# A change to a kernel

A Trainium2 kernel in Tile for eight cores. Each change is traced through the code before it is run; then its result is given, and at the end why.

## The reference

~~~python
import numpy as np
import jax
import jax.numpy as jnp
def _softmax(x, axis=-1):
    return jax.nn.softmax(x, axis=axis)
def _gelu(x):
    return jax.nn.gelu(x, approximate=True)
def _silu(x):
    return jax.nn.silu(x)
def _sigmoid(x):
    return jax.nn.sigmoid(x)
def _layernorm(x, axis=-1, eps=1e-05):
    m = jnp.mean(x, axis=axis, keepdims=True)
    v = jnp.var(x, axis=axis, keepdims=True)
    return (x - m) / jnp.sqrt(v + eps)
def _scatter_add(tgt, idx, src, axis=0):
    return tgt.at[idx].add(src)
def _segment_sum(src, seg, n):
    return jax.ops.segment_sum(src, seg, n)
kernel_name = 'mk_seq_preln_d1_jaxref_r4_d991a8'
def setup_float32(seed: int=0):
    np.random.seed(seed)
    _w = jnp.asarray
    def _L0_attn_setup():
        import jax, jax.numpy as jnp
        import numpy as np
        D_MODEL = 256
        N_HEADS = 16
        D_K = D_MODEL // N_HEADS
        THETA = 10000.0
        def _rope(x, pos):
            half = D_K // 2
            inv_freq = THETA ** (-jnp.arange(0, half, dtype=jnp.float32) * 2.0 / D_K)
            ang = pos[:, None].astype(jnp.float32) * inv_freq[None, :]
            cos, sin = (jnp.cos(ang), jnp.sin(ang))
            x1, x2 = (x[..., 0::2], x[..., 1::2])
            r1 = x1 * cos - x2 * sin
            r2 = x1 * sin + x2 * cos
            out = jnp.stack([r1, r2], axis=-1).reshape(x.shape)
            return out
        key = jax.random.key(0)
        ks = jax.random.split(key, 5)
        b, s = (4, 512)
        sc = 1.0 / np.sqrt(D_MODEL)
        return {'x': jax.random.normal(ks[0], (b, s, D_MODEL), dtype=jnp.float32), 'Wq': jax.random.normal(ks[1], (D_MODEL, D_MODEL), dtype=jnp.float32) * sc, 'Wk': jax.random.normal(ks[2], (D_MODEL, D_MODEL), dtype=jnp.float32) * sc, 'Wv': jax.random.normal(ks[3], (D_MODEL, D_MODEL), dtype=jnp.float32) * sc, 'Wo': jax.random.normal(ks[4], (D_MODEL, D_MODEL), dtype=jnp.float32) * sc}
    _L0_attn_in = _L0_attn_setup()
    def _L0_ffn_setup():
        import jax, jax.numpy as jnp
        import numpy as np
        INT8_MAX = 127.0
        def _absmax_scale(x, axes):
            amax = jnp.max(jnp.abs(x), axis=axes, keepdims=True)
            return jnp.maximum(amax, 1e-12) / INT8_MAX
        key = jax.random.key(0)
        k1, k2 = jax.random.split(key)
        lhs = jax.random.normal(k1, (4, 2048, 256), dtype=jnp.float32)
        rhs = jax.random.normal(k2, (256, 256), dtype=jnp.float32)
        return {'lhs': lhs, 'rhs': rhs}
    _L0_ffn_in = _L0_ffn_setup()
    _d = {'L0_attn_x': _L0_attn_in['x'], 'L0_attn_Wq': _L0_attn_in['Wq'], 'L0_attn_Wk': _L0_attn_in['Wk'], 'L0_attn_Wv': _L0_attn_in['Wv'], 'L0_attn_Wo': _L0_attn_in['Wo'], 'L0_ffn_rhs': _L0_ffn_in['rhs']}
    _x0 = _d['L0_attn_x']
    _d['L0_attn_x'] = jax.random.normal(jax.random.fold_in(jax.random.key(0), 1), (8, 1024, 256), dtype=_x0.dtype)
    del _x0
    return _d
def reference_float32(L0_attn_x, L0_attn_Wq, L0_attn_Wk, L0_attn_Wv, L0_attn_Wo, L0_ffn_rhs):
    def _L0_attn_ref(x, Wq, Wk, Wv, Wo):
        import jax, jax.numpy as jnp
        import numpy as np
        D_MODEL = 256
        N_HEADS = 16
        D_K = D_MODEL // N_HEADS
        THETA = 10000.0
        def _rope(x, pos):
            half = D_K // 2
            inv_freq = THETA ** (-jnp.arange(0, half, dtype=jnp.float32) * 2.0 / D_K)
            ang = pos[:, None].astype(jnp.float32) * inv_freq[None, :]
            cos, sin = (jnp.cos(ang), jnp.sin(ang))
            x1, x2 = (x[..., 0::2], x[..., 1::2])
            r1 = x1 * cos - x2 * sin
            r2 = x1 * sin + x2 * cos
            out = jnp.stack([r1, r2], axis=-1).reshape(x.shape)
            return out
        b, s, _ = x.shape
        pos = jnp.arange(s)
        def split_heads(t):
            return t.reshape(b, s, N_HEADS, D_K).transpose(0, 2, 1, 3).reshape(b * N_HEADS, s, D_K)
        q = split_heads(x @ Wq.T)
        k = split_heads(x @ Wk.T)
        v = split_heads(x @ Wv.T)
        q = _rope(q, pos)
        k = _rope(k, pos)
        score = jnp.einsum('bqd,bkd->bqk', q, k)
        causal = jnp.tril(jnp.ones((s, s), dtype=bool))
        score = jnp.where(causal[None], score, -jnp.inf)
        attn = jax.nn.softmax(score / jnp.sqrt(jnp.float32(D_K)), axis=-1)
        out = jnp.einsum('bqk,bkd->bqd', attn, v)
        out = out.reshape(b, N_HEADS, s, D_K).transpose(0, 2, 1, 3).reshape(b, s, D_MODEL)
        return out @ Wo.T
    def _L0_ffn_ref(lhs, rhs):
        import jax, jax.numpy as jnp
        import numpy as np
        INT8_MAX = 127.0
        def _absmax_scale(x, axes):
            amax = jnp.max(jnp.abs(x), axis=axes, keepdims=True)
            return jnp.maximum(amax, 1e-12) / INT8_MAX
        lhs_scale = _absmax_scale(lhs, (2,))
        rhs_scale = _absmax_scale(rhs, (0,))
        q_lhs = jnp.clip(jnp.round(lhs / lhs_scale), -INT8_MAX, INT8_MAX).astype(jnp.int8)
        q_rhs = jnp.clip(jnp.round(rhs / rhs_scale), -INT8_MAX, INT8_MAX).astype(jnp.int8)
        acc = jax.lax.dot_general(q_lhs, q_rhs, (((2,), (0,)), ((), ())), preferred_element_type=jnp.int32)
        return acc.astype(jnp.float32) * lhs_scale * rhs_scale
    x = L0_attn_x
    x = x + _L0_attn_ref(_layernorm(x, axis=-1), L0_attn_Wq, L0_attn_Wk, L0_attn_Wv, L0_attn_Wo)
    x = x + _L0_ffn_ref(_layernorm(x, axis=-1), L0_ffn_rhs)
    return x
_drawn_inputs = setup_float32
def setup_float32(seed=0):
    import zlib
    import numpy as np
    out = dict(_drawn_inputs(seed))
    spreads = {}
    factors = {}
    for name, (base, spread) in spreads.items():
        noise = np.random.default_rng([zlib.crc32(name.encode()), seed]).standard_normal(out[name].shape)
        drawn = base * np.exp(spread * noise) if base else spread * noise
        out[name] = jnp.asarray(drawn.astype(out[name].dtype))
    for name, factor in factors.items():
        out[name] = (out[name] * factor).astype(out[name].dtype)
    return out
def setup_inputs():
    return {k: jnp.asarray(v).astype(jnp.bfloat16) for k, v in setup_float32(0).items()}
def reference(**inputs):
    out = reference_float32(**{k: v.astype(jnp.float32) for k, v in inputs.items()})
    return jax.tree.map(lambda v: v.astype(jnp.bfloat16), out)
~~~

## The kernel

This version passes the check below. Lines that stand in the diff are not repeated here, as marked.

~~~python
import ml_dtypes
import numpy as np
import concourse.bass as bass
from concourse import mybir
from concourse.libnrt import PhysicalAddress, get_dma_mask_from_physical, logical_to_physical_core_id
BF = mybir.dt.bfloat16
F32 = mybir.dt.float32
ACTF = mybir.ActivationFunctionType
ALU = mybir.AluOpType
AX = mybir.AxisListType
ENG = mybir.EngineType
S = 1024
D = 256
H = 16
DK = 16
MAGIC = 12582912.0
def input_shard_spec():
    return {"L0_attn_x": (("core_a", "core_b", "hbm"), None, None)}
def _consts():
    sel = np.zeros((128, 256), np.float32)
    for h in range(8):
        for r in range(16):
            col = (h // 4) * 128 + 32 * (h % 4) + r
            sel[16 * h + r, col] = 1.0
            if r % 2 == 0:
                sel[16 * h + r + 1, col + 16] = -1.0
            else:
                sel[16 * h + r - 1, col + 16] = 1.0
    mdup = np.zeros((128, 128), np.float32)
    for i in range(4):
        for r in range(16):
            for a in (0, 16):
                for b in (0, 16):
                    mdup[32 * i + a + r, 32 * i + b + r] = 1.0
    ident = np.eye(128, dtype=np.float32)
    half = DK // 2
    inv = (10000.0 ** (-np.arange(half, dtype=np.float32) * np.float32(2.0) / np.float32(DK))).astype(np.float32)
    ang = np.arange(S, dtype=np.float32)[:, None] * inv[None, :]
    cos, sin = np.cos(ang), np.sin(ang)
    tab = np.zeros((128, S), np.float32)
    for i in range(4):
        for r in range(16):
            tab[32 * i + r] = cos[:, r // 2]
            tab[32 * i + 16 + r] = sin[:, r // 2]
    c1 = np.concatenate([sel, mdup, ident], 1).astype(ml_dtypes.bfloat16)
    return c1, tab.astype(ml_dtypes.bfloat16)
def kernel(tc, ins, outs):
    nc = tc.nc
    x = ins["L0_attn_x"]
    out = outs[0]
    c1_np, tab_np = _consts()
    c1_d = nc.inline_tensor(c1_np, name="c1const")
    tab_d = nc.inline_tensor(tab_np, name="ropetab")
    from contextlib import ExitStack
# ... lines 55 to 90 stand in the diff
            for hf in range(2):
# ... lines 92 to 101 stand in the diff
                for rt in range(2):
# ... lines 103 to 151 stand in the diff
            ps = psM.tile([128, 2, 2, 128], BF, name="ps", tag="M")
            for ct in range(2):
                for dt in range(2):
                    nc.tensor.transpose(ps[:, ct, dt, :], rhs[:, dt, ct * 128:(ct + 1) * 128], ident)
            rt = T([128, 2, 256], F32, "rhsT")
            nc.vector.tensor_copy(out=rt[:], in_=ps[:].rearrange("p a b c -> p a (b c)"))
            am = T([128, 2], F32, "rham")
            nc.vector.tensor_reduce(out=am[:], in_=rt[:], axis=AX.X, op=ALU.max, apply_absolute_value=True)
            sc = T([128, 2], F32, "rhsc")
            nc.vector.tensor_scalar(out=sc[:], in0=am[:], scalar1=1e-12, scalar2=1.0 / 127.0, op0=ALU.max, op1=ALU.mult)
            inv = T([128, 2], F32, "rhinv")
            nc.vector.reciprocal(out=inv[:], in_=sc[:])
            qt = T([128, 2, 256], F32, "rhq")
            qb = T([128, 2, 256], BF, "rhqb")
# ... lines 166 to 286 stand in the diff
                node = arm.node_id_4
                phys0 = logical_to_physical_core_id(base, node)
                if r:
                    pa = PhysicalAddress.from_phys(phys0, node_id=node)
                    cc.remote_dma(land[c][:, r, :, :], obs[c][:], remote_sem=cc.sems[c], pid=pa.pnc, routing_id=pa.rid, dma_engine_mask=get_dma_mask_from_physical(arm.pa.phys, phys0))
                else:
                    if c == 0:
# ... lines 294 to 317 stand in the diff
~~~

## The check

Each version is built for the chip and then run in the instruction-level simulator with its race detector on. The run must end, and the outputs must be finite and agree with the reference within bounds. A version can fail by a data race, a semaphore race, a deadlock, NaN or inf, wrong values, a read of memory that it has not written, or a refusal by the build. The simulator fills memory that was never written with NaN and refuses most reads of bytes that still belong to an earlier tile. Tile gives a tile its slot at its first write; tiles of one tag take their slots in the order in which the code first writes them, while other ready work may be reordered; a deadlock over slots is found when the kernel is built. The race detector takes semaphore waits and drains, with what follows from them, as order. Queue order serves between TensorE's matmuls and transposes, except in the row-tile case below; on another engine it does not order a compute instruction's write after an earlier compute instruction's read, whatever the distance. It also counts as data races, when nothing orders them, two engines on one PSUM bank and 32-partition quadrant, reads included; two matmuls from different row tiles of one tiling mode into one bank and quadrant; and two Pool instructions in which different Q7 cores both read or both write the same 16 partitions, the cores being counted from each operand's start partition. A wait on an engine's compute instruction covers its earlier compute instructions. Most reads of SBUF or PSUM bytes last written under another tensor's name are refused, padding included.

## Change 1, to the kernel above

~~~diff
--- before.py
+++ after.py
@@ -55,36 +55,50 @@
     with ExitStack() as st:
         cp = st.enter_context(tc.sbuf_pool(name="consts", bufs=1))
         wk = st.enter_context(tc.sbuf_pool(name="work", bufs=2))
-        pp = st.enter_context(tc.sbuf_pool(name="probs", bufs=6))
+        pp = st.enter_context(tc.sbuf_pool(name="probs", bufs=10))
         psS = st.enter_context(tc.psum_pool(name="psS", bufs=3))
         psA = st.enter_context(tc.psum_pool(name="psA", bufs=1))
         psM = st.enter_context(tc.psum_pool(name="psM", bufs=1))
         dp = st.enter_context(tc.tile_pool(name="dram", bufs=1, space=bass.MemoryType.DRAM))
         def T(shape, dt, name):
             return cp.tile(shape, dt, name=name)
-        xs = [T([128, 4, D], BF, f"x{t}") for t in range(2)]
+        xs = [T([128, 2, D], BF, f"x{t}") for t in range(4)]
         c1 = T([128, 512], BF, "c1")
         tab = T([128, S], BF, "tab")
+        rhs = T([128, 2, D], BF, "rhs")
+        W = {n: T([128, 2, D], BF, n) for n in ("Wq", "Wk", "Wv", "Wo")}
         xf = x[:, :, :].flatten_outer_dims()
-        for t in range(2):
-            nc.sync.dma_start(out=xs[t][:], in_=xf[t * 512:(t + 1) * 512, :].rearrange("(t p) d -> p t d", p=128))
-            if t == 0:
-                nc.sync.dma_start(out=c1[:], in_=c1_d[:, :])
-        W = {}
-        for n in ("Wq", "Wk", "Wv", "Wo"):
-            W[n] = T([128, 2, D], BF, n)
-            nc.scalar.dma_start(out=W[n][:], in_=ins["L0_attn_" + n][:, :].rearrange("(t p) d -> p t d", p=128))
-        nc.sync.dma_start(out=tab[:], in_=tab_d[:, :])
-        rhs = T([128, 2, D], BF, "rhs")
-        nc.sync.dma_start(out=rhs[:], in_=ins["L0_ffn_rhs"][:, :].rearrange("(t p) d -> p t d", p=128))
+        def loadx(eng, t):
+            eng.dma_start(out=xs[t][:], in_=xf[t * 256:(t + 1) * 256, :].rearrange("(t p) d -> p t d", p=128))
+        def loadw(eng, dst, src):
+            eng.dma_start(out=dst[:], in_=src[:, :].rearrange("(t p) d -> p t d", p=128))
+        loadx(nc.sync, 0)
+        loadw(nc.scalar, W["Wq"], ins["L0_attn_Wq"])
+        nc.sync.dma_start(out=c1[:], in_=c1_d[:, :])
+        loadw(nc.scalar, W["Wk"], ins["L0_attn_Wk"])
+        nc.sync.dma_start(out=tab[:, 0:512], in_=tab_d[:, 0:512])
+        loadx(nc.sync, 1)
+        loadw(nc.sync, W["Wv"], ins["L0_attn_Wv"])
+        nc.sync.dma_start(out=tab[:, 512:], in_=tab_d[:, 512:])
+        loadx(nc.sync, 2)
+        loadx(nc.sync, 3)
+        loadw(nc.sync, W["Wo"], ins["L0_attn_Wo"])
+        loadw(nc.sync, rhs, ins["L0_ffn_rhs"])
         sel = c1[:, 0:256]
         mdup = c1[:, 256:384]
         ident = c1[:, 384:512]
+        warm = T([128, 512], BF, "warm")
+        nc.vector.memset(warm[:], 0.0)
         mhalf = T([128, 4], F32, "mhalf")
         nc.gpsimd.memset(mhalf[:], -0.5)
-        vaug = [T([128, 4, H, 32], BF, f"vaug{t}") for t in range(2)]
-        for t in range(2):
+        actw = T([128, 1], BF, "actw")
+        nc.scalar.activation(out=actw[:], in_=warm[:, 0:1], func=ACTF.Exp)
+        vaug = [T([128, 2, H, 32], BF, f"vaug{t}") for t in range(4)]
+        for t in range(4):
             nc.gpsimd.memset(vaug[t][:, :, :, 16:32], 1.0)
+        wps = psM.tile([128, 512], F32, name="wps", tag="M")
+        for _ in range(8):
+            nc.tensor.matmul(wps[:], lhsT=warm[:, 0:128], rhs=warm[:], start=True, stop=True)
         wT = {}
         for n in ("Wq", "Wk"):
             ps = psS.tile([128, 2, 512], F32, name="ps", tag="S")
@@ -92,10 +106,7 @@
                 for rt in range(2):
                     nc.tensor.matmul(ps[:, hf, rt * 256:(rt + 1) * 256], lhsT=W[n][:, rt, hf * 128:(hf + 1) * 128], rhs=sel, start=True, stop=True)
             wT[n] = T([128, 2, 512], BF, n + "T")
-            if n == "Wq":
-                nc.scalar.copy(out=wT[n][:], in_=ps[:])
-            else:
-                nc.vector.tensor_copy(out=wT[n][:], in_=ps[:])
+            nc.scalar.copy(out=wT[n][:], in_=ps[:])
         def prep_plain(n):
             ps = psM.tile([128, 2, 2, 128], BF, name="ps", tag="M")
             for hf in range(2):
@@ -103,49 +114,56 @@
                     nc.tensor.transpose(ps[:, hf, rt, :], W[n][:, rt, hf * 128:(hf + 1) * 128], ident)
             wT[n] = T([128, 2, 256], BF, n + "T")
             nc.vector.tensor_copy(out=wT[n][:], in_=ps[:].rearrange("p a b c -> p a (b c)"))
-        qe = [[T([128, 2, 512], BF, f"qe{g}{t}") for t in range(2)] for g in range(4)]
-        ks = [[T([128, 512], BF, f"ks{g}{t}") for t in range(2)] for g in range(4)]
-        xTs = [T([128, 2, 512], BF, f"xT{t}") for t in range(2)]
-        def prologue(th):
-            stats = wk.tile([128, 4, 6], F32, name="stats", tag="pst")
-            mv = wk.tile([128, 4, 2], F32, name="mv", tag="pmv")
-            rstd = wk.tile([128, 4], F32, name="rstd", tag="prs")
-            xh = wk.tile([128, 4, D], BF, name="xh", tag="pxh")
-            for t in range(4):
-                nc.vector.bn_stats(out=stats[:, t, :], in_=xs[th][:, t, :])
+        qe = [[T([128, 2, 256], BF, f"qe{g}{t}") for t in range(4)] for g in range(4)]
+        ks = [[T([128, 256], BF, f"ks{g}{t}") for t in range(4)] for g in range(4)]
+        xTs = [T([128, 2, 256], BF, f"xT{t}") for t in range(4)]
+        def prologue(c):
+            early = c < 2
+            stats = wk.tile([128, 2, 6], F32, name="stats", tag="pst")
+            mv = wk.tile([128, 2, 2], F32, name="mv", tag="pmv")
+            rstd = wk.tile([128, 2], F32, name="rstd", tag="prs")
+            xh = wk.tile([128, 2, D], BF, name="xh", tag="pxh")
+            for t in range(2):
+                nc.vector.bn_stats(out=stats[:, t, :], in_=xs[c][:, t, :])
                 nc.vector.bn_aggr(out=mv[:, t, :], in_=stats[:, t, :])
-            ve = wk.tile([128, 4], F32, name="ve", tag="pve")
+            ve = wk.tile([128, 2], F32, name="ve", tag="pve")
             nc.vector.tensor_scalar(out=ve[:], in0=mv[:, :, 1], scalar1=1e-5, scalar2=None, op0=ALU.add)
-            nc.gpsimd.tensor_tensor(out=rstd[:], in0=ve[:], in1=mhalf[:], op=ALU.pow)
-            for t in range(4):
-                nc.vector.tensor_scalar(out=xh[:, t, :], in0=xs[th][:, t, :], scalar1=mv[:, t, 0:1], scalar2=rstd[:, t:t + 1], op0=ALU.subtract, op1=ALU.mult)
-            pt = psM.tile([128, 2, 512], BF, name="pt", tag="M")
-            for t in range(4):
+            nc.gpsimd.tensor_tensor(out=rstd[:], in0=ve[:], in1=mhalf[:, 0:2], op=ALU.pow)
+            for t in range(2):
+                nc.vector.tensor_scalar(out=xh[:, t, :], in0=xs[c][:, t, :], scalar1=mv[:, t, 0:1], scalar2=rstd[:, t:t + 1], op0=ALU.subtract, op1=ALU.mult)
+            yield
+            xT = xTs[c]
+            pt = psM.tile([128, 2, 256], BF, name="pt", tag="M")
+            for t in range(2):
                 for hf in range(2):
                     nc.tensor.transpose(pt[:, hf, t * 128:(t + 1) * 128], xh[:, t, hf * 128:(hf + 1) * 128], ident)
-            xT = xTs[th]
-            (nc.scalar.copy if th == 0 else nc.vector.tensor_copy)(out=xT[:], in_=pt[:])
+            (nc.scalar.copy if c == 0 else nc.vector.tensor_copy)(out=xT[:], in_=pt[:])
+            yield
+            tb = tab[:, c * 256:(c + 1) * 256].unsqueeze(1).to_broadcast([128, 2, 256])
             for g in range(4):
-                ps = psS.tile([128, 2, 512], F32, name="ps", tag="S")
+                if early:
+                    ps = psS.tile([128, 2, 512], F32, name="ps", tag="S")[:, 0, :].rearrange("p (a q) -> p a q", a=2)
+                else:
+                    ps = psM.tile([128, 2, 256], F32, name="ps", tag="M")[:]
                 for a, n in enumerate(("Wq", "Wk")):
                     for hf in range(2):
                         nc.tensor.matmul(ps[:, a, :], lhsT=wT[n][:, hf, g * 128:(g + 1) * 128], rhs=xT[:, hf, :], start=hf == 0, stop=hf == 1)
-                tb = tab[:, th * 512:(th + 1) * 512].unsqueeze(1).to_broadcast([128, 2, 512])
-                nc.vector.tensor_tensor(out=qe[g][th][:], in0=ps[:], in1=tb, op=ALU.mult)
-                kp = psM.tile([128, 512], F32, name="kp", tag="M")
-                nc.tensor.matmul(kp[:], lhsT=mdup, rhs=qe[g][th][:, 1, :], start=True, stop=True)
-                if th == 0:
-                    nc.scalar.copy(out=ks[g][th][:], in_=kp[:])
-                else:
-                    nc.vector.tensor_copy(out=ks[g][th][:], in_=kp[:])
+                nc.vector.tensor_tensor(out=qe[g][c][:], in0=ps, in1=tb, op=ALU.mult)
+                yield
+                kp = psM.tile([128, 256], F32, name="kp", tag="M")
+                nc.tensor.matmul(kp[:], lhsT=mdup, rhs=qe[g][c][:, 1, :], start=True, stop=True)
+                (nc.scalar.copy if c == 0 else nc.vector.tensor_copy)(out=ks[g][c][:], in_=kp[:])
+                yield
                 if g == 0:
-                    if th == 0:
-                        prep_plain("Wv")
-                    ps = psS.tile([128, 2, 512], F32, name="ps", tag="S")
-                    for tt in range(4):
+                    if early:
+                        ps = psS.tile([128, 2, 512], F32, name="ps", tag="S")[:, 0, :].rearrange("p (a q) -> p a q", a=2)
+                    else:
+                        ps = psM.tile([128, 2, 256], F32, name="ps", tag="M")[:]
+                    for tt in range(2):
                         for hf in range(2):
-                            nc.tensor.matmul(ps[:, tt // 2, (tt % 2) * 256:(tt % 2 + 1) * 256], lhsT=xT[:, hf, tt * 128:(tt + 1) * 128], rhs=wT["Wv"][:, hf, :], start=hf == 0, stop=hf == 1)
-                    nc.vector.tensor_copy(out=vaug[th][:, :, :, 0:16], in_=ps[:].rearrange("p a (b h d) -> p (a b) h d", b=2, h=H))
+                            nc.tensor.matmul(ps[:, tt, :], lhsT=xT[:, hf, tt * 128:(tt + 1) * 128], rhs=wT["Wv"][:, hf, :], start=hf == 0, stop=hf == 1)
+                    nc.vector.tensor_copy(out=vaug[c][:, :, :, 0:16], in_=ps.rearrange("p b (h d) -> p b h d", h=H))
+                    yield
         qrhs = T([128, 2, D], BF, "qrhs")
         rsc = T([128, D], F32, "rsc")
         def prep_ffn():
@@ -166,121 +184,167 @@
             for ct in range(2):
                 nc.vector.tensor_scalar(out=qt[:, ct, :], in0=rt[:, ct, :], scalar1=inv[:, ct:ct + 1], scalar2=MAGIC, op0=ALU.mult, op1=ALU.add)
             nc.vector.tensor_scalar(out=qb[:], in0=qt[:], scalar1=MAGIC, scalar2=None, op0=ALU.subtract)
-            nc.vector.tensor_scalar(out=qb[:], in0=qb[:], scalar1=127.0, scalar2=-127.0, op0=ALU.min, op1=ALU.max)
-            ps2 = psM.tile([128, 2, 2, 128], BF, name="ps2", tag="M")
-            for ct in range(2):
-                for dt in range(2):
-                    nc.tensor.transpose(ps2[:, dt, ct, :], qb[:, ct, dt * 128:(dt + 1) * 128], ident)
-            nc.vector.tensor_copy(out=qrhs[:], in_=ps2[:].rearrange("p a b c -> p a (b c)"))
             sc2 = T([128, 2], F32, "rhsc2")
             nc.vector.tensor_scalar(out=sc2[:], in0=sc[:], scalar1=1.0 / 127.0, scalar2=None, op0=ALU.mult)
             scd = dp.tile([2, 128], F32, name="scd")
             nc.sync.dma_start(out=scd[:, :].rearrange("t p -> p t"), in_=sc2[:])
             nc.sync.dma_start(out=rsc[:], in_=scd[:, :].flatten().partition_broadcast(128))
-        accT = [[T([128, 256], BF, f"accT{b}{g}") for g in range(4)] for b in range(2)]
-        def attention(c):
-            th, qo = c // 2, (c % 2) * 256
+            yield
+            ps2 = psM.tile([128, 2, 2, 128], BF, name="ps2", tag="M")
+            for ct in range(2):
+                for dt in range(2):
+                    nc.tensor.transpose(ps2[:, dt, ct, :], qb[:, ct, dt * 128:(dt + 1) * 128], ident)
+            nc.vector.tensor_scalar(out=qrhs[:], in0=ps2[:].rearrange("p a b c -> p a (b c)"), scalar1=127.0, scalar2=-127.0, op0=ALU.min, op1=ALU.max)
+            yield
+        CH = [[0, 1], [2, 3], [4, 5], [6], [7]]
+        accT = [[T([128, 128 * len(q)], BF, f"accT{c}{g}") for g in range(4)] for c, q in enumerate(CH)]
+        def unit_list(c):
+            q = CH[c]
+            nq = 128 * len(q)
+            units, cur, off = [], [], 0
+            for kt in range(q[-1] + 1):
+                lo = 128 if (len(q) == 2 and kt == q[1]) else 0
+                if off + nq - lo > 512:
+                    units.append(cur)
+                    cur, off = [], 0
+                cur.append((kt, lo, nq - lo, off))
+                off += nq - lo
+            units.append(cur)
+            return units
+        class Step:
+            pass
+        steps = []
+        for c in range(len(CH)):
+            ul = unit_list(c)
             for g in range(4):
-                acc = psA.tile([128, 256], F32, name="acc", tag="A")
-                for pr in range(2):
-                    for j in range(c + 1):
-                        diag = j == c
-                        sp = psS.tile([128, 2, 512], F32, name="sp", tag="S")
-                        pt = pp.tile([128, 2, 512], BF, name="pt", tag="P")
-                        for b in range(2):
-                            kt = 2 * j + b
-                            for hh in range(2):
-                                i = pr * 2 + hh
-                                lo = 128 if diag and b else 0
-                                n = 256 - lo
-                                nc.tensor.matmul(
-                                    sp[:, hh, b * 256:b * 256 + n],
-                                    lhsT=ks[g][kt // 4][32 * i:32 * i + 32, (kt % 4) * 128:(kt % 4 + 1) * 128],
-                                    rhs=qe[g][th][32 * i:32 * i + 32, 0, qo + lo:qo + 256],
-                                    start=True, stop=True)
-                        w = 384 if diag else 512
-                        nc.scalar.activation(out=pt[:, :, 0:w], in_=sp[:, :, 0:w], func=ACTF.Exp, scale=0.25)
-                        if diag:
-                            pv = pt[:].rearrange("p h (b q) -> p h b q", b=2)[:, :, :, 0:128]
-                            nc.gpsimd.affine_select(out=pv, in_=pv, pattern=[[0, 2], [0, 2], [1, 128]], compare_op=ALU.is_ge, fill=0.0, base=0, channel_multiplier=-1)
-                        for b in range(2):
-                            kt = 2 * j + b
-                            for hh in range(2):
-                                i = pr * 2 + hh
-                                h = g * 4 + i
-                                lo = 128 if diag and b else 0
-                                n = 256 - lo
-                                nc.tensor.matmul(
-                                    acc[32 * i:32 * i + 32, lo:256],
-                                    lhsT=vaug[kt // 4][:, kt % 4, h, :],
-                                    rhs=pt[:, hh, b * 256:b * 256 + n],
-                                    start=(j == 0 and b == 0), stop=(diag and b == 1))
-                nc.vector.tensor_copy(out=accT[c % 2][g][:], in_=acc[:])
-        obs = [T([128, 2, D], BF, f"ob{c}") for c in range(4)]
+                for k, u in enumerate(ul):
+                    s = Step()
+                    s.c, s.g, s.u, s.first, s.last, s.pts = c, g, u, k == 0, k == len(ul) - 1, [None, None]
+                    steps.append(s)
+        def qap(g, i, q0, n):
+            t, o = q0 // 256, q0 % 256
+            return qe[g][t][32 * i:32 * i + 32, 0, o:o + n]
+        def QK(s, pr):
+            sp = psS.tile([128, 2, 512], F32, name="sp", tag="S")
+            pt = pp.tile([128, 2, 512], BF, name="pt", tag="P")
+            s.pts[pr] = pt
+            q = CH[s.c]
+            for kt, lo, n, off in s.u:
+                for hh in range(2):
+                    i = pr * 2 + hh
+                    nc.tensor.matmul(
+                        sp[:, hh, off:off + n],
+                        lhsT=ks[s.g][kt // 2][32 * i:32 * i + 32, (kt % 2) * 128:(kt % 2 + 1) * 128],
+                        rhs=qap(s.g, i, q[0] * 128 + lo, n),
+                        start=True, stop=True)
+            w = s.u[-1][3] + s.u[-1][2]
+            nc.scalar.activation(out=pt[:, :, 0:w], in_=sp[:, :, 0:w], func=ACTF.Exp, scale=0.25)
+            if s.last:
+                if len(q) == 2:
+                    pv = pt[:].rearrange("p h (b q) -> p h b q", b=2)[:, :, :, 0:128]
+                    pat = [[0, 2], [0, 2], [1, 128]]
+                else:
+                    o = s.u[-1][3]
+                    pv = pt[:, :, o:o + 128]
+                    pat = [[0, 2], [1, 128]]
+                nc.gpsimd.affine_select(out=pv, in_=pv, pattern=pat, compare_op=ALU.is_ge, fill=0.0, base=0, channel_multiplier=-1)
+        accs = {}
+        done_c = set()
+        def PV(s):
+            nq = 128 * len(CH[s.c])
+            if s.first:
+                accs[s.g] = psA.tile([128, 256], F32, name="acc", tag="A")
+            acc = accs[s.g]
+            for k, (kt, lo, n, off) in enumerate(s.u):
+                for i in range(4):
+                    nc.tensor.matmul(
+                        acc[32 * i:32 * i + 32, lo:lo + n],
+                        lhsT=vaug[kt // 2][:, kt % 2, s.g * 4 + i, :],
+                        rhs=s.pts[i // 2][:, i % 2, off:off + n],
+                        start=(s.first and k == 0), stop=(s.last and k == len(s.u) - 1))
+            if s.last:
+                nc.vector.tensor_copy(out=accT[s.c][s.g][:], in_=acc[:, 0:nq])
+                if s.g == 3:
+                    done_c.add(s.c)
+        obs = [T([128, len(q), D], BF, f"ob{c}") for c, q in enumerate(CH)]
         def post(c):
-            at = psM.tile([128, 2, 512], BF, name="at", tag="M")
-            for t in range(2):
+            while c not in done_c:
+                yield
+            nt = len(CH[c])
+            W2 = 128 * nt
+            at = psM.tile([128, nt, 512], BF, name="at", tag="M")
+            for t in range(nt):
                 for g in range(4):
-                    nc.tensor.transpose(at[:, t, g * 128:(g + 1) * 128], accT[c % 2][g][:, t * 128:(t + 1) * 128], ident)
+                    nc.tensor.transpose(at[:, t, g * 128:(g + 1) * 128], accT[c][g][:, t * 128:(t + 1) * 128], ident)
             av = at[:].rearrange("p t (h e) -> p (t h) e", e=32)
-            rec = wk.tile([128, 32, 1], F32, name="rec", tag="rec")
+            rec = wk.tile([128, 16 * nt, 1], F32, name="rec", tag="rec")
             nc.vector.reciprocal(out=rec[:], in_=av[:, :, 16:17])
-            o = wk.tile([128, 32, 16], BF, name="o", tag="o")
-            nc.vector.tensor_tensor(out=o[:], in0=av[:, :, 0:16], in1=rec[:].to_broadcast([128, 32, 16]), op=ALU.mult)
-            ov = o[:].rearrange("p (t a h) e -> p t a (h e)", t=2, a=2)
-            ot = psM.tile([128, 2, 256], BF, name="ot", tag="M")
-            for t in range(2):
+            o = wk.tile([128, 16 * nt, 16], BF, name="o", tag="o")
+            nc.vector.tensor_tensor(out=o[:], in0=av[:, :, 0:16], in1=rec[:].to_broadcast([128, 16 * nt, 16]), op=ALU.mult)
+            yield
+            ov = o[:].rearrange("p (t a h) e -> p t a (h e)", t=nt, a=2)
+            ot = psM.tile([128, 2, W2], BF, name="ot", tag="M")
+            for t in range(nt):
                 for a in range(2):
                     nc.tensor.transpose(ot[:, a, t * 128:(t + 1) * 128], ov[:, t, a, :], ident)
-            oT = wk.tile([128, 2, 256], BF, name="oT", tag="oT")
+            oT = wk.tile([128, 2, W2], BF, name="oT", tag="oT")
             nc.vector.tensor_copy(out=oT[:], in_=ot[:])
-            y = psM.tile([128, 2, D], F32, name="y", tag="M")
-            for t in range(2):
+            yield
+            y = psM.tile([128, nt, D], F32, name="y", tag="M")
+            for t in range(nt):
                 for a in range(2):
                     nc.tensor.matmul(y[:, t, :], lhsT=oT[:, a, t * 128:(t + 1) * 128], rhs=wT["Wo"][:, a, :], start=a == 0, stop=a == 1)
-            x1 = wk.tile([128, 2, D], F32, name="x1", tag="x1")
-            nc.vector.tensor_tensor(out=x1[:], in0=y[:], in1=xs[c // 2][:, (c % 2) * 2:(c % 2) * 2 + 2, :], op=ALU.add)
-            st6 = wk.tile([128, 2, 6], F32, name="st6", tag="st6")
-            mv = wk.tile([128, 2, 2], F32, name="mv2", tag="mv2")
-            for t in range(2):
+            x1 = wk.tile([128, nt, D], F32, name="x1", tag="x1")
+            q0 = CH[c][0]
+            nc.vector.tensor_tensor(out=x1[:], in0=y[:], in1=xs[q0 // 2][:, q0 % 2:q0 % 2 + nt, :], op=ALU.add)
+            st6 = wk.tile([128, nt, 6], F32, name="st6", tag="st6")
+            mv = wk.tile([128, nt, 2], F32, name="mv2", tag="mv2")
+            for t in range(nt):
                 nc.vector.bn_stats(out=st6[:, t, :], in_=x1[:, t, :])
                 nc.vector.bn_aggr(out=mv[:, t, :], in_=st6[:, t, :])
-            ve = wk.tile([128, 2], F32, name="ve2", tag="ve2")
-            rstd = wk.tile([128, 2], F32, name="rstd2", tag="rstd2")
+            ve = wk.tile([128, nt], F32, name="ve2", tag="ve2")
+            rstd = wk.tile([128, nt], F32, name="rstd2", tag="rstd2")
             nc.vector.tensor_scalar(out=ve[:], in0=mv[:, :, 1], scalar1=1e-5, scalar2=None, op0=ALU.add)
-            nc.gpsimd.tensor_tensor(out=rstd[:], in0=ve[:], in1=mhalf[:, 0:2], op=ALU.pow)
-            d = wk.tile([128, 2, D], F32, name="d", tag="d")
-            for t in range(2):
+            nc.gpsimd.tensor_tensor(out=rstd[:], in0=ve[:], in1=mhalf[:, 0:nt], op=ALU.pow)
+            d = wk.tile([128, nt, D], F32, name="d", tag="d")
+            for t in range(nt):
                 nc.vector.tensor_scalar(out=d[:, t, :], in0=x1[:, t, :], scalar1=mv[:, t, 0:1], scalar2=None, op0=ALU.subtract)
-            am = wk.tile([128, 2], F32, name="am", tag="am")
+            am = wk.tile([128, nt], F32, name="am", tag="am")
             nc.vector.tensor_reduce(out=am[:], in_=d[:], axis=AX.X, op=ALU.max, apply_absolute_value=True)
-            aml = wk.tile([128, 2], F32, name="aml", tag="aml")
+            aml = wk.tile([128, nt], F32, name="aml", tag="aml")
             nc.vector.tensor_tensor(out=aml[:], in0=am[:], in1=rstd[:], op=ALU.mult)
             nc.vector.tensor_scalar(out=aml[:], in0=aml[:], scalar1=1e-12, scalar2=None, op0=ALU.max)
-            qs = wk.tile([128, 2], F32, name="qs", tag="qs")
+            qs = wk.tile([128, nt], F32, name="qs", tag="qs")
             nc.vector.reciprocal(out=qs[:], in_=aml[:])
             nc.vector.scalar_tensor_tensor(out=qs[:], in0=qs[:], scalar=127.0, in1=rstd[:], op0=ALU.mult, op1=ALU.mult)
-            qf = wk.tile([128, 2, D], F32, name="qf", tag="qf")
-            qb = wk.tile([128, 2, D], BF, name="qb", tag="qb")
-            for t in range(2):
+            qf = wk.tile([128, nt, D], F32, name="qf", tag="qf")
+            qb = wk.tile([128, nt, D], BF, name="qb", tag="qb")
+            for t in range(nt):
                 nc.vector.tensor_scalar(out=qf[:, t, :], in0=d[:, t, :], scalar1=qs[:, t:t + 1], scalar2=MAGIC, op0=ALU.mult, op1=ALU.add)
             nc.vector.tensor_scalar(out=qb[:], in0=qf[:], scalar1=MAGIC, scalar2=None, op0=ALU.subtract)
-            qt = psM.tile([128, 2, 256], BF, name="qt", tag="M")
-            for t in range(2):
+            yield
+            yield
+            yield
+            qt = psM.tile([128, 2, W2], BF, name="qt", tag="M")
+            for t in range(nt):
                 for a in range(2):
                     nc.tensor.transpose(qt[:, a, t * 128:(t + 1) * 128], qb[:, t, a * 128:(a + 1) * 128], ident)
-            qT = wk.tile([128, 2, 256], BF, name="qT", tag="qT")
+            qT = wk.tile([128, 2, W2], BF, name="qT", tag="qT")
             nc.vector.tensor_scalar(out=qT[:], in0=qt[:], scalar1=127.0, scalar2=-127.0, op0=ALU.min, op1=ALU.max)
-            f = psM.tile([128, 2, D], F32, name="f", tag="M")
-            for t in range(2):
+            yield
+            f = psM.tile([128, nt, D], F32, name="f", tag="M")
+            for t in range(nt):
                 for a in range(2):
                     nc.tensor.matmul(f[:, t, :], lhsT=qT[:, a, t * 128:(t + 1) * 128], rhs=qrhs[:, a, :], start=a == 0, stop=a == 1)
-            fs = wk.tile([128, 2, D], F32, name="fs", tag="fs")
-            for t in range(2):
+            fs = wk.tile([128, nt, D], F32, name="fs", tag="fs")
+            for t in range(nt):
                 nc.vector.scalar_tensor_tensor(out=fs[:, t, :], in0=f[:, t, :], scalar=aml[:, t:t + 1], in1=rsc[:], op0=ALU.mult, op1=ALU.mult)
             nc.vector.tensor_tensor(out=obs[c][:], in0=fs[:], in1=x1[:], op=ALU.add)
-        land = [T([128, 8, 2, D], BF, f"land{c}") for c in range(4)]
+            yield
+        land = [T([128, 8, len(q), D], BF, f"land{c}") for c, q in enumerate(CH)]
         def send(cc, c):
+            nt = len(CH[c])
+            q0 = CH[c][0]
             for arm in tc.SwitchCoreId([ENG.Pool, ENG.SP], n=256):
                 r = arm.logical % 8
                 base = arm.logical - r
@@ -294,24 +358,76 @@
                         cc.wait_entry_barrier(synchronizes=[land[0][:]])
                     n = sum(bin(get_dma_mask_from_physical(logical_to_physical_core_id(base + q, node), phys0)).count("1") for q in range(1, 8))
                     cc.wait_inc(cc.sems[c], n, acquire=[land[c][:]])
-                    nc.sync.dma_start(out=out[0, c * 256:(c + 1) * 256, :].rearrange("(t p) d -> p t d", p=128), in_=obs[c][:])
-                    for t in range(2):
-                        lo = c * 256 + t * 128
+                    nc.sync.dma_start(out=out[0, q0 * 128:(q0 + nt) * 128, :].rearrange("(t p) d -> p t d", p=128), in_=obs[c][:])
+                    for t in range(nt):
+                        lo = (q0 + t) * 128
                         nc.sync.dma_start(out=out[1:8, lo:lo + 128, :].rearrange("r p d -> p r d"), in_=land[c][:, 1:8, t, :])
-        prologue(0)
-        attention(0)
-        prologue(1)
-        prep_plain("Wo")
-        prep_ffn()
-        with tc.collective(replica_groups=[list(range(8))], shared_outs=[l[:] for l in land], sems=4) as cc:
-            attention(1)
-            post(0)
-            send(cc, 0)
-            attention(2)
-            post(1)
-            send(cc, 1)
-            attention(3)
-            post(2)
-            send(cc, 2)
-            post(3)
-            send(cc, 3)
+            yield
+        def wo_prep():
+            prep_plain("Wo")
+            yield
+        def wv_prep():
+            prep_plain("Wv")
+            yield
+        def chain(*gs):
+            for g in gs:
+                yield from g
+        def zipped(a, b):
+            a, b = iter(a), iter(b)
+            done = [False, False]
+            while not all(done):
+                for k, it in enumerate((a, b)):
+                    if not done[k]:
+                        try:
+                            next(it)
+                            yield
+                        except StopIteration:
+                            done[k] = True
+        LAG = 2
+        with tc.collective(replica_groups=[list(range(8))], shared_outs=[l[:] for l in land], sems=len(CH)) as cc, \
+                tc.manual_schedule(engines={ENG.PE, ENG.Activation, ENG.Pool}):
+            p0, p1 = prologue(0), prologue(1)
+            def adv(g, n=1):
+                for _ in range(n):
+                    next(g, None)
+            adv(p0)
+            prep_plain("Wv")
+            adv(p0)
+            adv(p1)
+            adv(p0, 2)
+            pend = []
+            idx = 0
+            def run_step(extras, per):
+                nonlocal idx
+                s = steps[idx]
+                QK(s, 0)
+                adv(extras, per[0])
+                QK(s, 1)
+                pend.append(s)
+                if len(pend) > LAG:
+                    PV(pend.pop(0))
+                adv(extras, per[1])
+                idx += 1
+            run_step(p0, (1, 2))
+            run_step(p0, (0, 2))
+            adv(p1, 1)
+            run_step(p0, (0, 2))
+            run_step(p1, (1, 3))
+            ex = chain(p1, prologue(2))
+            for _ in range(8):
+                run_step(ex, (1, 2))
+            adv(ex, 100)
+            ex = chain(zipped(chain(wo_prep(), prep_ffn(), post(0)), prologue(3)), send(cc, 0), post(1))
+            for _ in range(12):
+                run_step(ex, (1, 1))
+            ex2 = chain(ex, send(cc, 1), post(2), send(cc, 2))
+            for _ in range(8):
+                run_step(ex2, (1, 1))
+            ex3 = chain(ex2, post(3), send(cc, 3))
+            for _ in range(8):
+                run_step(ex3, (1, 1))
+            while pend:
+                PV(pend.pop(0))
+            adv(ex3, 100)
+            adv(post(4), 100)
+            adv(send(cc, 4), 100)
~~~

### Trace

1. Hunks in order.
 - `probs` goes from 6 to 10 slots. x, vaug, qe, ks and xT split into four 256-row tiles, loads are reordered, and `tab` loads in two halves.
 - Added: `warm`, `actw`, and `wps` (tag M, eight matmuls). Both wT copies move to ACT.
 - `prologue` becomes a generator over 256 rows. Its `ps` is tag S when early, else tag M.
 - `prep_ffn` yields, and the clip moves after the transpose.
 - Attention becomes `CH`, `unit_list`, `QK`, `PV`. `post` and `send` become generators over five chunks.
 - The driver runs inside `tc.collective(... sems=len(CH))` and `tc.manual_schedule` for PE, ACT and Pool.

2. New first readers. `warm` is memset whole before `actw` reads column 0 and the warm matmuls read it. `actw` and `wps` are never read. `tab[:, 0:512]` serves c = 0, 1 and `tab[:, 512:]` serves c = 2, 3, so `tab[:, c*256:(c+1)*256]` always falls within a loaded half. vaug columns 16:32 come from the memset and 0:16 from the prologue.

3. PSUM size. Tag S: [128,2,512] F32 is 4 KiB, 2 banks, times 3 gives 6. Tag A takes 1. The largest M tile is `wps`, 512×4 = 2048 bytes, one bank; `at` with nt=2 is 2×512×2 = 2048; `ps`, `y` and `f` are 2×256×4 = 2048. Total 8 of 8 banks. SBUF grows by 8 KiB for probs and 1 KiB for warm; accT goes from 8 tiles of 512 bytes to 12×512 + 8×256 = 8 KiB; land stays at 32 KiB.

4. Units by hand.
 - c=0: kt0 gives (0,0,256,0). For kt1, lo=128 and 256+128 = 384 fits: (1,128,128,256). One unit.
 - c=1: kt0 and kt1 fill 512. kt2 opens a unit, and kt3 lands at offset 256.
 - c=2: three units.
 - c=3: kt0..3, then 4,5,6 at 0,128,256. c=4: 0..3, then 4..7 with the last at 384.

 Steps: 4+8+12+8+8 = 40. The driver runs 1+1+1+1+8+12+8+8 = 40, so `steps[idx]` stays in bounds.

5. Is the mask on the right columns? For two-tile chunks the view takes columns 0:128 and 256:384, the two diagonal blocks, within w=384. For single-tile chunks `o = s.u[-1][3]` is 256 (c=3) or 384 (c=4), and w is 384 or 512. Exp has written every byte the Pool reads. Queries: c=3 gives q0=768, tile 3 offset 0; c=4 gives 896, tile 3 offset 128. Residual: `xs[3][:,0:1]` and `[:,1:2]`. These agree.

6. Does a step read ks, qe or vaug before the prologue writes them in the trace? Prologue segments: 1 xh, 2 xT, 3 qe0, 4 ks0, 5 vaug, 6/7 g1, 8/9 g2, 10/11 g3.
 - Before step 0, p0 has done segments 1 to 4, so step 0 has g0. It then advances segment 5, and afterwards 6 and 7. Step 1 reads g1 and advances 8, 9; step 2 reads g2 and advances 10, 11; step 3 reads g3.
 - PV(step 0) is issued in step 2, after vaug[0] at segment 5.
 - p1 has segment 1, then 2, then segment 3 in step 3, then 4, 5, 6. Step 4 (c=1, g0) needs qe[0][1]: written. Step 5 needs ks[0][1]: written. Segments 7 to 9 come in step 4, and 10, 11 in step 5; step 6 reads g1. PV(step 5) comes in step 7, after vaug[1].
 - prologue(2) is finished by `adv(ex, 100)` before step 12.
 - In the twelve c=2 steps there are 24 advances. The zipped side yields 1+2+7 = 10 plus 11 = 21, `send(cc,0)` is the 22nd, and post(1) gets two. So prologue(3) ends before step 24 reads qe[g][3].

7. Can post(c) read accT too early? `while c not in done_c` holds it until PV with g=3 emits its copy. post(3) waits over step 32 and half of step 33, where PV(step 31) runs; enough advances remain, and `adv(ex3, 100)` finishes. The last PVs drain before post(4), so it does not spin its 100 advances away. wo_prep and prep_ffn precede post(0), giving wT["Wo"], qrhs and rsc.

8. Can single-slot tag M deadlock under fixed PE order? It is enough that each M tile is consumed before the generator yields, since zipped switches only then. Late ps is multiplied into qe, or copied to vaug, then yield. kp is copied, then yield. prep_ffn ps is copied to rt before its first yield, and ps2 to qrhs. at feeds rec and o before the yield; likewise ot, y, qt, f. No M tile crosses a yield, so the next first write never waits on a later PE instruction.

9. Other slots. Tag S: sp is consumed by Exp inside `QK`, and early ps by DVE before its yield. Tag A: the copy is emitted in the same PV as `s.last`, ahead of the next first write. Tag P: at most three steps, six tiles, are alive; ten slots put reuse five steps later, and that PV has been issued. wk tags have two slots; p0 and p1 overlap with two xh, and posts run in sequence. Program order is thus a consistent order for PE, ACT and Pool. How the builder treats manual_schedule around the SwitchCoreId block is not printed.

10. PSUM flags and banks. QK uses 32-row tiles; `sp[:, hh, ...]` gives each hh its own bank, so one bank sees one row tile until Exp releases it. In PV, K=128 and four column groups write partitions 32i. `start` fires only at k==0 of the first unit, over all nq columns, and per quadrant. The Trainium skill's PSUM page says first_mm clears the bank over only the written quadrants, so group i does not disturb another. In the prologue, `ps[:, 0]` is complete before the start of `ps[:, 1]` clears the bank's bits; bits only, not data.

11. Operands. `qrhs` clips from a bf16 PSUM read into SBUF on DVE: the PSUM page permits bf16 reads. Rounded values up to 128 are exact in bf16, so moving the clip keeps the numbers. Pool operands `mhalf`, ve, rstd and pt are all SBUF and start at partition 0. With nt=1, `at` rearranges to 16 heads of 32, and rec and o are sized 16·nt.

12. Collective. Five sems match five sends, each with its own sem; land[c] and obs[c] share nt; output rows are q0·128 onward, 2+2+2+1+1 tiles = 1024 rows. Each `wait_inc` keeps its own count n. Pool waits in send(0) for obs[0], whose inputs all come from instructions issued earlier, so later affine_selects do not feed it. The entry barrier stays at c==0; its remaining lines are left out.

13. Weighing. The riskiest access is the single M bank shared by zipped post and prologue under fixed order; the consumer-before-yield pattern closes it. The read-before-write count closes at step 0 to 6 and step 24. The residue is unseen builder behaviour of manual scheduling with the collective. The forecast is a pass.

Verdict before the run: it passes the check (chance of passing: 82 in 100).

### Result

The version passed the check.

## Why change 1 passed

A near version produced NaN or inf:

~~~text
concourse.bass_interp.WorkerFailure: Worker process crashed during simulation: 1 (exit code 1), 4 (exit code 1), 8 (exit code 1)
Worker 1 raised bass_rust.NonfiniteError: at_2677 has 512 nan elements, 25%
(The other workers' errors are in this exception's `raised`, and on stderr.)
~~~

From that version to this one:

~~~diff
--- before.py
+++ after.py
@@ -250,4 +250,5 @@
                 nc.gpsimd.affine_select(out=pv, in_=pv, pattern=pat, compare_op=ALU.is_ge, fill=0.0, base=0, channel_multiplier=-1)
         accs = {}
+        done_c = set()
         def PV(s):
             nq = 128 * len(CH[s.c])
@@ -264,6 +265,10 @@
             if s.last:
                 nc.vector.tensor_copy(out=accT[s.c][s.g][:], in_=acc[:, 0:nq])
+                if s.g == 3:
+                    done_c.add(s.c)
         obs = [T([128, len(q), D], BF, f"ob{c}") for c, q in enumerate(CH)]
         def post(c):
+            while c not in done_c:
+                yield
             nt = len(CH[c])
             W2 = 128 * nt
~~~

The easiest place to break is `post(3)`, because the order in which the code issues writes and reads decides what `accT` holds.

Chunk 3 owns steps 24 to 31, and its g=3 units are steps 30 and 31. With `LAG = 2`, `PV` of step 31 is issued in step 33. The eight steps 24 to 31 give `ex2` 16 advances, but only 5+1+7+1 = 14 yields remain in it. So in step 32 the first `adv(extras, per[0])` already enters `post(3)`. By then `PV` has run only through step 29, that is g=0, 1 and 2.

`while c not in done_c` makes `post(3)` yield until `done_c.add(s.c)` runs, after the g=3 copy into `accT`.

The near version lacks the set, the add and the loop. Its message fits `post(3)`. With `nt` = 1 the reciprocal reads `av[:, :, 16:17]`: 128×16 = 2048 elements. One unwritten group of four heads is 128×4 = 512, or 25%, and memory never written holds NaN. Chunk 4 is also one tile wide, but the loop `while pend:` drains before `post(4)`.

The rule is the stated one on never-written memory, applied to program order in the code. Chip behaviour of the near version: not run.

The trace in hindsight. The forecast was right. Step 7 decided it: it asked whether `post(c)` could read `accT` too early, and counted that `post(3)` is held through step 32 and half of step 33, until `PV` of step 31. Recounting gives the same. Two side remarks are false, and neither bears on the result. Step 1 says that both `wT` copies move to ACT, but the `Wq` copy was already `nc.scalar.copy`; only the `Wk` copy moves. Step 12 says that the remaining lines of the entry barrier are left out, but the listing and the diff together print `send` whole, with `cc.wait_entry_barrier(synchronizes=[land[0][:]])` under `if c == 0:`.

Step 13 ranked the single M bank as riskiest; the near run points to the `accT` read of step 7 instead.

Step 9, on manual scheduling around the switch, rested on behaviour not printed. The pass settles that doubt for the simulator.

To carry over. When a consumer is moved into a generator that is advanced on a schedule separate from its lagged producer, count the advance that first enters it against the step that issues the last producing write, especially where the earlier chain runs out of yields.
